# A change to a kernel

A Trainium2 kernel in raw Bass. Each change is traced through the code before it is run; then its result is given, and at the end why.

## The kernel

This version passes the check below. Parts that the changes do not touch are left out, as marked.

~~~python
import numpy as np
import concourse.bass as bass
import concourse.mybir as mybir
from contextlib import ExitStack
F32 = mybir.dt.float32
BF16 = mybir.dt.bfloat16
I32 = mybir.dt.int32
U32 = mybir.dt.uint32
U16 = mybir.dt.uint16
ALU = mybir.AluOpType
ACT = mybir.ActivationFunctionType
AX = mybir.AxisListType
def after(engine, sem, value):
    if not isinstance(value, int) or value > 0:
        engine.wait_ge(sem, value)
class Links:
    def __init__(self, engine, sem):
        self.engine, self.sem, self.base, self.at = engine, sem, 0, 0
    def inc(self, instruction):
        instruction.then_inc(self.sem, 1)
        self.at += 1
    def wait(self):
        self.engine.wait_ge(self.sem, self.base + self.at)
    def __call__(self, instruction):
        self.inc(instruction)
        self.wait()
# ... lines 27 to 47 left out
def build(nc, x, src, dst, etype, ew, weight, alpha, bias, w_self, gamma, beta, out):
    P = 128
    N, D = x.shape
    E = src.shape[0]
    BASES = weight.shape[0]
    TYPES = alpha.shape[0]
    N_BLOCKS = -(-N // P)
    N_PAD = N_BLOCKS * P
    LAST_ROWS = N - (N_BLOCKS - 1) * P
    CHUNKS = E // P
    EXTRA = N_BLOCKS - 1
    UNROLL = 8
    LEAD, SUM_BANKS = 4, 3
    STEPS = CHUNKS + EXTRA
    SPANS = -(-STEPS // P)
    NATC = -(-CHUNKS // P)
    NATW = NATC * P
    WHOLE = CHUNKS // P
    REST = CHUNKS - WHOLE * P
    GB = 7
    GROUPS = N_BLOCKS // GB
    GW = GB * P
    RING = GROUPS // 2
    HW = D + 1
    EPS = 1e-5
    SORT = 4
    GC = SORT * P
    GS = GC + EXTRA
    FULL = WHOLE // SORT
    LC = CHUNKS - FULL * GC
    LS = LC + EXTRA
    L_STEPS = FULL * GS + LS
    G_SPANS, L_SPANS = -(-GS // P), -(-LS // P)
    SLOTS = 32
    ORDER = list(range(FULL - 1)) + [FULL, FULL - 1]
    BEHIND = 4
    CREDIT = P
    HALF_SRC = N_BLOCKS // 2 * P
    PAD_KEY = float(np.array([8159 << 18], np.uint32).view(np.float32)[0])
    QT = 4
    LAG = EXTRA
    HELD = 16
    AHEAD_BLOCKS, AHEAD_AT, AHEAD_EVERY = 3, 18, 16
    NORM_AT = (8, 66, 76)
    BIAS_AT = 400
    row_scaled_at = [GB * (g + 1) + 15 for g in range(GROUPS - 3)] + [N_BLOCKS + k for k in (6, 11, 13)]
    row_summed_at = [GB * (g + 1) + 16 for g in range(GROUPS - 3)] + [N_BLOCKS + k for k in (10, 12, 14)]
    BATCH = 8
    EARLY = list(range(SLOTS + 4, SLOTS + 4 + 3 * 544, 3))
    FETCH_LEAD = 12
    BATCHES = len(EARLY) // BATCH
    STAGES = SLOTS // BATCH
# ... lines 100 to 109 left out
    def parts_of(t):
        return 5 if tasks[t][0] == "compare" else 2 if tasks[t][2] == 7 else 1
# ... lines 112 to 117 left out
    first_move = {keys_from + 2 * key_ops * (p + 1) + 10: p for p in range(n_pieces)}
    sort_from = keys_from + 2 * key_ops * n_pieces + 24
    move_at, at = {}, 0
    for t in moves:
        earlier = [u for u in compares if u < t]
        at = max(slot_end[tasks[t][5]] + 7, slot_end[earlier[-3]] + 1, at + 4)
# ... lines 124 to 129 left out
    turn_at = {}
    for m in range(2, SPANS):
        for part, at in enumerate((8, 12, 16, 20, 24)):
            turn_at[0, P * (m - 2) + at] = (part, 0, m)
    group_at, at = {}, table_at
# ... lines 135 to 142 left out
    ends_at = at + 8
    assert combine_at > 64 and ends_at + 100 < CHUNKS
    COUNTED = (0, 9, 13, GROUPS)
    c = ExitStack()
    with c:
        def sb(name, shape, dt=F32):
            return c.enter_context(nc.sbuf_tensor(name, shape, dt))
        def sem(name):
            return c.enter_context(nc.semaphore(name))
        def several(name, n):
            return [sem(f"{name}_{k}") for k in range(n)]
        def two(name):
            return several(name, 2)
        def dram(name, shape, dt=F32):
            return nc.dram_tensor(name, shape, dt, kind="Internal").ap()
        def sems(names):
            return [sem(n) for n in names.split()]
# ... lines 160 to 166 left out
        Y_FIRST = 2 * NATW + N_BLOCKS * HW
        rings = sb("rings", [P, SLOTS * HW])
# ... lines 169 to 194 left out
        ident, ones_sq, minus_p = (sb(n, [P, P]) for n in ("ident", "ones_sq", "minus_p"))
# ... lines 196 to 214 left out
        O = sb("O", [P, UNROLL, P])
# ... lines 216 to 223 left out
        end_i, end_f = work[:, 5760:5760 + SORT].bitcast(I32), work[:, 5792:5792 + NATC]
# ... lines 225 to 227 left out
        SUMS, AHEAD = 6, 3
# ... lines 229 to 234 left out
        HALF = GROUPS // 2
# ... lines 236 to 241 left out
        bank = [c.enter_context(nc.psum_tensor(f"bank{k}", [P, 512], F32)) for k in range(8)]
# ... lines 243 to 254 left out
        XS, RS = 4, 3
# ... lines 256 to 262 left out
        onehot_ready, step_summed, y_added = (several(n, 3) for n in ("onehot_ready", "step_summed", "y_added"))
# ... lines 264 to 266 left out
        reach_made, blocks_made, sel_made, rel_made, span_done = \
            sems("reach_made blocks_made sel_made rel_made span_done")
        ends_ready, ends_turned, row_loaded = sems("ends_ready ends_turned row_loaded")
# ... lines 270 to 277 left out
        block = c.enter_context(nc.Block())
        def several_words(engine, of, n):
            return nc.values_load_multi_w_load_instructions(
                of[0:1, n * HELD // 2:(n + 1) * HELD // 2], engines=(engine,), min_val=0, max_val=P * P - 1,
                skip_runtime_bounds_check_because="two block numbers below 128 are packed in a word")[1]
        def field(held, at):
            w = held[at % HELD // 2]
            return w >> 7 if at % 2 else w % P
        def rows_of(t, g, n=GB):
            return t[g * GW:g * GW + n * P, :].rearrange("(b p) f -> p b f", p=P)
        def y_group(g):
            return Y[:, g * (GB * HW):(g + 1) * (GB * HW)].rearrange("p (b f) -> p b f", f=HW)
        def flat(a, p):
            return a[:, pieces[p][0] * P:(pieces[p][-1] + 1) * P]
        def halves(a, p, d):
            y = d if d < 7 else d - 7
            v = flat(a, p).rearrange("p (n two s) -> p n two s", two=2, s=1 << y)
            return v[:, :, 0, :], v[:, :, 1, :]
        def like(a, p, d):
            y = d if d < 7 else d - 7
            n = len(pieces[p]) * P // 2
            return a[:, 0:n].rearrange("p (n s) -> p n s", s=1 << y)
        def node_group(g):
            return (g + GROUPS // 2) % GROUPS
        def rows_out(queue, g):
            n = node_group(g)
            if n == GROUPS - 1:
                queue.dma_start(rows_of(out, n, GB - 1), sums[g][:, 0:GB - 1, :]).then_inc(out_stored, 16)
                queue.dma_start(out[(N_BLOCKS - 1) * P:N, :], sums[g][0:LAST_ROWS, GB - 1, :]).then_inc(out_stored, 16)
            else:
                queue.dma_start(rows_of(out, n), sums[g]).then_inc(out_stored, 16)
        def group(g):
            return len(pieces[g]), (GC if g < FULL else LC), (GS if g < FULL else LS), g * GC, g * GS
        early_at = {n: r for r, n in enumerate(EARLY)}
        at_piece = {g: (sum(LC if h == FULL else GC for h in ORDER[:k]), sum(LS if h == FULL else GS for h in ORDER[:k]))
                    for k, g in enumerate(ORDER)}
        filled, landing_of, staging_of = [0] * SLOTS, [{}, {}, {}], {}
        for p in range(3):
            if p == 2:
                for r in range(len(EARLY)):
                    filled[r % SLOTS] += 16
                    staging_of[r] = filled[r % SLOTS]
            for n in range(CHUNKS):
                if p < 2 or n not in early_at:
                    filled[n % SLOTS] += 16
                    landing_of[p][n] = filled[n % SLOTS]
        def piece_of(n):
            return next(g for g in reversed(ORDER) if n >= at_piece[g][0])
        def key_unit(u):
            cols = slice(2 * u * P, min(2 * u + 2, NATC) * P)
            return slice(0, P if 2 * u < WHOLE else REST), cols
        def first_step(p, n):
            if p < 2:
                return n
            first, step = at_piece[piece_of(n)]
            return step + n - first
        def column(p, n):
            return n if p < 2 else piece_of(n) * GC + n - at_piece[piece_of(n)][0]
        def span_number(p, g, m):
            return m if p == 0 else SPANS + g * G_SPANS + m
        norm_ahead = {at + part: (g, part) for g, at in enumerate(NORM_AT) for part in range(GB if g < 2 else AHEAD_BLOCKS)}
        def self_of(b):
            return bank[(b + 1) % 2 if b < AHEAD_BLOCKS else 7][:, 0:D]
        def span_sources(p, g, m):
            tiles = NATC if p == 0 else len(pieces[g])
            return [(k, m - k) for k in range(2) if 0 <= m - k < tiles]
        @block.sync
        def _(sp):
            def tiles_in(to, of, loaded):
                full = WHOLE * P
                sp.dma_start(to[0:REST, full:NATW], of[full * P:E].rearrange("(p e) -> p e", e=P)).then_inc(loaded, 16)
                sp.dma_start(to[:, 0:full].rearrange("p (t e) -> p t e", e=P),
                             of[0:full * P].rearrange("(t p e) -> p t e", p=P, e=P)).then_inc(loaded, 16)
            def x_in(g):
                k = g % XS
                after(sp, x_used, g - XS + 1)
                if g == GROUPS - 1:
                    sp.dma_start(grp[k][:, 0:GB - 1, :], rows_of(x, g, GB - 1)).then_inc(x_or_early_loaded[k], 16)
                    sp.dma_start(grp[k][0:LAST_ROWS, GB - 1, :], x[(N_BLOCKS - 1) * P:N, :]).then_inc(x_or_early_loaded[k], 16)
                else:
                    sp.dma_start(grp[k], rows_of(x, g)).then_inc(x_or_early_loaded[k], 16)
# ... lines 359 to 376 left out
            def relay(p):
# ... lines 378 to 380 left out
                for n in range(CHUNKS + BEHIND):
# ... lines 382 to 396 left out
                    if 0 <= m < CHUNKS - SLOTS and (m % 2 or m == CHUNKS - SLOTS - 1):
# ... lines 398 to 401 left out
                        blk = field(held, at)
                        sp.wait_ge(step_summed[p], blk + (first_step(p, m) + 1))
                        sp.sem_inc(slot_free[p], 1 + m % 2)
            for p in range(2):
# ... lines 406 to 437 left out
        def _(pool):
            def rows_at(ap):
                return bass.IndirectOffsetOnAxis(ap=ap, axis=0)
# ... lines 441 to 444 left out
            pool.memset(zero[:, :], 0.0).then_inc(zero_made, 1)
            pool.memset(ring3[:, :, D:HW], 1.0).then_inc(ones_set, 1)
            need = [pool.value_load(dst[(g + 1) * GC * P - 1:(g + 1) * GC * P].unsqueeze(0), min_val=0, max_val=N - 1)
                    for g in range(piece_of(EARLY[-1]) + 1)]
# ... lines 449 to 456 left out
            for p in range(2):
                for k in range(RING):
                    pool.wait_ge(table_stored[k], 32 * (p + 1))
                if p == 0:
                    pool.wait_ge(edges_copied, -(-NATC // 4))
                for n in range(CHUNKS):
                    after(pool, slot_free[p], n - SLOTS + 1)
                    pool.indirect_dma_start(ring3[:, n % SLOTS, 0:D], None, tabs_d[p], rows_at(src_t[:, n:n + 1])) \
                        .then_inc(rows_gathered[n % SLOTS], 16)
            for r, n in enumerate(EARLY):
# ... lines 467 to 470 left out
                if r < SLOTS:
                    last = CHUNKS - 1 - (CHUNKS - 1 - r) % SLOTS
                    pool.wait_ge(step_summed[1], last + EXTRA + 1)
                elif r % BATCH == 0:
                    pool.wait_ge(early_stored[k % STAGES], 16 * (k // STAGES))
# ... lines 476 to 491 left out
        def _(pe):
            pe.wait_ge(consts_ready, 1)
            pe.wait_ge(first_onehots, 1)
            for j in range(NATC):
                mm = pe.matmul(bank[2][:, 0:N_BLOCKS], lo[:, j, :], hi[:, j, :], start=j == 0, stop=j == NATC - 1)
            mm.then_inc(hist_made, 1)
            pe.wait_ge(cum_ready, 1)
            pe.matmul(bank[3][:, 0:N_BLOCKS], upto, hist, start=True, stop=False)
            pe.matmul(bank[3][:, 0:N_BLOCKS], ones_sq[:, :], cumx, start=False, stop=True).then_inc(cum_made, 1)
            pe.transpose(bank[4][0:NATC, 0:P], first_f[:, 2, :], ident[:, :]).then_inc(ends_turned, 1)
            pe.wait_ge(src_cast, 1)
            for n, j0 in enumerate(range(0, NATC, 4)):
# ... lines 504 to 509 left out
            for k in range(len(COUNTED) - 1):
                a, b = COUNTED[k] * GB, COUNTED[k + 1] * GB
                pe.wait_ge(upto_ready, k + 1)
                pe.matmul(bank[2][:, a:b], shift, upto_n[:, a:b], start=True, stop=False)
                pe.matmul(bank[2][:, a:b], wrap, upto_x[:, a:b], start=False, stop=True).then_inc(before_made, 1)
            pe.matmul(bank[3][0:EXTRA, 0:1], upto_n[:, 0:EXTRA], last_p[:, :], start=True, stop=True) \
                .then_inc(before_made, 1)
            def key_move(p):
                a, b = pieces[p][0], pieces[p][-1] + 1
                pe.wait_ge(keys_made, p + 1)
                pe.wait_ge(load[3], 32)
                after(pe, moved, p)
                for of, to, made in ((nat_s, bank[6], moved_k), (nat_w, bank[7], moved_w)):
                    for j in range(a, b):
                        w = P if j < WHOLE else REST
                        tr = pe.transpose(to[:, (j - a) * P:(j - a) * P + w], of[0:w, j * P:(j + 1) * P],
                                          ident[0:w, 0:w])
                    tr.then_inc(made, 1)
            def move(t, which):
                p, before = tasks[t][1], tasks[t][5]
                a, to, made = (keys, bank[6], moved_k) if which == 0 else (wgts, bank[7], moved_w)
                if which == 0:
                    pe.wait_ge(tasks_done, before + 1)
                after(pe, moved, n_pieces + nth_move[t])
                v = flat(a, p)
                for q in range(len(pieces[p])):
                    tr = pe.transpose(to[:, q * P:(q + 1) * P], v[:, q * P:(q + 1) * P], ident[:, :])
                tr.then_inc(made, 1)
            def group_part(g, part):
                tiles = len(pieces[g])
                if part == 1:
                    pe.wait_ge(tasks_done, n_tasks)
                    pe.wait_ge(moved, n_pieces + len(moves))
                    pe.wait_ge(below_made, g + 1)
                    after(pe, turn_ready, g)
                    v = flat(keys, g)
                    for q in range(tiles):
                        tr = pe.transpose(bank[6][:, q * P:(q + 1) * P], v[:, q * P:(q + 1) * P], ident[:, :])
                    tr.then_inc(keys_turned, 1)
                elif part == 2:
                    pe.wait_ge(span_done, span_number(1, g, 0))
                    for q in range(tiles):
                        mm = pe.matmul(bank[3][0:EXTRA, 0:1], below[q], ones_sq[:, 0:1],
                                       start=q == 0, stop=q == tiles - 1)
                    mm.then_inc(chunks_counted, 1)
            def turn_part(p, part, g, m):
                n = span_number(p, g, m)
                sources = span_sources(p, g, m)
                chunk_rows = dst_a if p == 0 else src_a
                if part == 1:
                    pe.wait_ge(reach_made, n + 1)
                    after(pe, span_done, n)
                    pe.matmul(bank[3][:, 0:P], ones_sq[0:EXTRA, :], reach[0:EXTRA, :], start=True, stop=True) \
                        .then_inc(blocks_made, 1)
                elif part == 3:
                    pe.wait_ge(sel_made, n + 1)
                    mm = pe.matmul(bank[3][:, P:2 * P], minus_p[0:EXTRA, :], reach[0:EXTRA, :], start=True, stop=False)
                    for i, (k, q) in enumerate(sources):
                        mm = pe.matmul(bank[3][:, P:2 * P], chunk_rows[:, q * P:(q + 1) * P], sel[:, k, :],
                                       start=False, stop=i == len(sources) - 1)
                    if p:
                        v = flat(wgts, g)
                        for i, (k, q) in enumerate(sources):
                            mm = pe.matmul(bank[3][:, 2 * P:3 * P], v[:, q * P:(q + 1) * P], sel[:, k, :],
                                           start=i == 0, stop=i == len(sources) - 1)
                    mm.then_inc(rel_made, 1)
            def step(p, s, word_at, landing, o, to, width):
                if word_at % HELD == 0:
                    word[0] = several_words(mybir.EngineType.PE, words[p // 2], word_at // HELD)
                left = field(word[0], word_at)
                due = left + (landing + 1 - N_BLOCKS + CREDIT)
                slot = (due + (-CREDIT - 1) % SLOTS) % SLOTS
                if s == 0 or p == 2 and s % 2 == 0:
                    pe.wait_ge(onehot_ready[p], min(s + 2, STEPS if p < 2 else L_STEPS))
                elif s % 2 == 0:
                    pe.wait_ge(y_added[p], s - 1)
                pe.wait_ge(landed[p], due)
                pe.matmul(to[:, 0:width], O[:, o, :], rings[:, bass.ds(slot * HW, width)],
                          start=True, stop=True).then_inc(step_summed[p], 1)
            word = [None]
            pe.wait_ge(dst_ready, 1)
            pe.wait_ge(edges_copied, -(-NATC // 4))
            for m in range(2):
                for part in (1, 3):
                    turn_part(0, part, 0, m)
            for p in range(2):
                for s in range(STEPS if p == 0 else CHUNKS):
                    if s % P == 0 and p == 0:
                        pe.wait_ge(span_done, s // P + 1)
                    step(p, s, s, s, s % LEAD, bank[s % SUM_BANKS], D)
                    if p == 0 and s in first_move:
                        key_move(first_move[s])
                    if p * STEPS + s in move_at:
                        move(*move_at[p * STEPS + s])
                    if p and s in group_at:
                        group_part(*group_at[s])
                    if (p, s) in turn_at:
                        turn_part(p, *turn_at[p, s])
                    if p and s == ends_at:
                        pe.wait_ge(span_done, span_number(1, FULL, L_SPANS))
                        pe.transpose(bank[3][0:NATC, 0:P], end_f, ident[:, :]).then_inc(ends_turned, 1)
            def transposed(b):
                pe.wait_ge(h_written[1], b + 1)
                after(pe, ht_copied, b - 1)
                pe.transpose(bank[b % 2][:, 0:P], Y[:, b * HW:b * HW + D], ident[:, :]).then_inc(ht_made, 1)
            pe.wait_ge(wmat_made, 1)
            pe.wait_ge(span_done, span_number(1, FULL, L_SPANS))
            pe.wait_ge(small_loaded, 80)
            def edge_step(i):
                s = CHUNKS + i
                if s < STEPS:
                    pe.wait_ge(y_added[1], s - 1)
                    step(1, s, s, s, s % LEAD, bank[6 + i % 2], D)
            def typed_product(b, q):
                if q == 0:
                    pe.wait_ge(ht_copied, b + 1)
                if b:
                    pe.wait_ge(typed_by_act if q % 2 == 0 else typed_by_dve, 2 * (b - 1) + q // 2 + 1)
                pe.matmul(bank[2 + q][:, :], h_tr[:, b % 2, :],
                          wmat[:, q * QT:(q + 1) * QT, :].rearrange("p t f -> p (t f)"),
                          start=True, stop=True).then_inc(typed_made, 1)
            def self_product(b):
                after(pe, self_added, b)
                pe.matmul(self_of(b), h_tr[:, b % 2, :], wself, start=True, stop=True).then_inc(products_done, 1)
            for i in range(LAG):
                edge_step(i)
                b, k = divmod(i - AHEAD_AT, AHEAD_EVERY)
                if 0 <= b < AHEAD_BLOCKS:
                    if k == 0:
                        after(pe, self_added, b)
                        transposed(b)
                    elif k % 2 == 0 and k // 2 <= QT:
                        typed_product(b, k // 2 - 1)
                    elif k == 2 * QT + 2:
                        self_product(b)
            pe.wait_ge(self_added, AHEAD_BLOCKS)
            transposed(AHEAD_BLOCKS)
            pe.wait_ge(y_added[1], STEPS)
            for b in range(AHEAD_BLOCKS, N_BLOCKS):
                if b + 1 < N_BLOCKS:
                    transposed(b + 1)
                for q in range(QT):
                    typed_product(b, q)
                self_product(b)
            pe.wait_ge(ones_set, 1)
            s, base_n = 0, 0
            for g in ORDER:
                tiles, chunks, steps, _, _ = group(g)
                for j in range(steps):
                    step(2, s, g * G_SPANS * P + j, base_n + j, s % UNROLL, bank[s % UNROLL], HW)
                    s += 1
                base_n += chunks
        @block.scalar
        def _(act):
            def root(asked, given, n, a):
                act.wait_ge(asked, n)
                act.activation(a, a, ACT.Sqrt).then_inc(given, 1)
            def roots(phase, g):
                root(var_ready[phase], root_ready[phase], g + 1, rstd[:, g % 2, :])
            def normalised(phase, g, of):
                act.wait_ge(scales_ready[phase], g + 1)
                for b in range(GB):
                    t = act.activation(y_group(g)[:, b, 0:D], of[:, b, :], ACT.Relu,
                                       bias=nmr[:, g % 2, b:b + 1], scale=rstd[:, g % 2, b:b + 1])
                t.then_inc(h_written[phase], 1)
# ... lines 675 to 677 left out
            def src_copied(n):
                a = n * 4 * P
                w = min(4 * P, CHUNKS - a)
                act.wait_ge(edges_transposed, n + 1)
                act.copy(src_t[:, a:a + w], bank[n % 2][:, 0:w]).then_inc(edges_copied, 1)
            for g in range(GROUPS):
                roots(0, g)
                normalised(0, g, grp[g % XS])
                if g < -(-NATC // 4):
                    src_copied(g)
            act.wait_ge(zero_made, 1)
            for k in range(len(COUNTED) - 1):
                root(var_ready[0], root_ready[0], GROUPS + k + 1, dinv[:, COUNTED[k] * GB:COUNTED[k + 1] * GB])
                for g in range(COUNTED[k], COUNTED[k + 1]):
                    act.wait_ge(table_ready[0], g + 1)
                    act.copy(Y[:, g * GB * HW:(g + 1) * GB * HW], zero[:, 0:1].to_broadcast([P, GB * HW])) \
                        .then_inc(y_cleared, 1)
            def key_moved(p):
                a, w = pieces[p][0] * P, min(len(pieces[p]) * P, CHUNKS - pieces[p][0] * P)
                act.wait_ge(moved_k, p + 1)
                act.copy(keys[:, a:a + w], bank[6][:, 0:w])
                act.wait_ge(moved_w, p + 1)
                act.copy(wgts[:, a:a + w], bank[7][:, 0:w]).then_inc(moved, 1)
# ... lines 701 to 703 left out
            def moved_back(t):
                p = tasks[t][1]
                w = len(pieces[p]) * P
                act.wait_ge(moved_k, n_pieces + nth_move[t] + 1)
                act.copy(flat(keys, p), bank[6][:, 0:w])
                act.wait_ge(moved_w, n_pieces + nth_move[t] + 1)
                act.copy(flat(wgts, p), bank[7][:, 0:w]).then_inc(moved, 1)
# ... lines 711 to 735 left out
            def turned(b):
                act.wait_ge(ht_made, b + 1)
                after(act, products_done, b - 1)
                act.copy(h_tr[:, b % 2, :], bank[b % 2][:, 0:P]).then_inc(ht_copied, 1)
            def block_normalised(b):
                g, i = b // GB, b % GB
                if i == 0:
                    act.wait_ge(scales_ready[1], g + 1)
                act.activation(y_group(g)[:, i, 0:D], x1[g % SUMS][:, i, :], ACT.Relu, bias=nmr[:, g % 2, i:i + 1],
                               scale=rstd[:, g % 2, i:i + 1]).then_inc(h_written[1], 1)
            def res_in(g):
                after(act, res1_ready, g - AHEAD + 1)
                act.dma_start(xin[g % AHEAD], rows_of(xres[0], g)).then_inc(res0_loaded[g % AHEAD], 16)
            def typed_out(b):
                act.wait_ge(typed_by_act, 2 * b + 2)
                act.wait_ge(typed_by_dve, 2 * b + 2)
                act.dma_start(typed_d[b * P * TYPES:(b + 1) * P * TYPES, :].rearrange("(p t) f -> p (t f)", t=TYPES),
                              typed[b % 3].bitcast(I32)).then_inc(typed_stored[b % 3], 16)
            def sums_out(g):
                act.wait_ge(self_added, GB * (g + 1))
                after(act, sums_stored[g % 3], 16 * (g // 3))
                act.dma_start(rows_of(xres[1], g), x1[g % SUMS]).then_inc(sums_stored[g % 3], 16)
            for k in range(RS):
                act.wait_ge(res0_stored[k], 16 * ((GROUPS - k + RS - 1) // RS))
            act.wait_ge(span_done, span_number(1, FULL, L_SPANS))
            act.wait_ge(row_loaded, 32)
            for g in range(AHEAD):
# ... lines 763 to 821 left out
        def _(dve):
            link = Links(dve, dve_done)
            def wide(a, n=P):
                return a.unsqueeze(len(a.shape)).to_broadcast([*a.shape, n])
# ... lines 826 to 855 left out
            def bins(n):
                return iota_f[:, 0:n].unsqueeze(1).to_broadcast([P, NATC, n])
# ... lines 858 to 881 left out
            link(dve.scalar_tensor_tensor(end_mask[:, 1, :], end_mask[:, 1, :], mask_p[:, 1:2].bitcast(F32),
                                          end_mask[:, 0, :], ALU.mult, ALU.max))
            def pack_ends(p, of):
                after(dve, row_loaded, 16 * p)
                link(dve.tensor_tensor(end_t, of, end_mask[:, p, :], ALU.max))
                w2 = end_t.rearrange("t (n k) -> t n k", k=2)
                link(dve.scalar_tensor_tensor(end_w[:, :], w2[:, :, 1], float(P), w2[:, :, 0], ALU.mult, ALU.add))
                dve.sem_inc(ends_ready, 1)
            dve.wait_ge(ends_turned, 1)
            pack_ends(0, bank[4][0:NATC, 0:P])
            link.inc(dve.memset(keys[:, CHUNKS:NATW], PAD_KEY))
# ... lines 893 to 896 left out
            def count_rows(g):
                h = g % 3
                dve.wait_ge(dst_rows_loaded[h], 16 * GB * (g // 3 + 1))
                link(dve.tensor_tensor(cmp, drow[:, h, :, :], wide(node_f[:, g * GB:(g + 1) * GB]), ALU.is_le))
                link(dve.tensor_reduce(count[:, g * GB:(g + 1) * GB], cmp, AX.X, ALU.add))
                dve.sem_inc(rows_counted, 1)
            def statistics(phase, g, of, width):
                k = g % 2
                for b in range(GB):
                    t = dve.bn_stats(bns[:, k, b, :], of[:, b, 0:width])
                link(t)
                for b in range(GB):
                    t = dve.bn_aggr(mv[:, k, b, :], bns[:, k, b, :])
                link(t)
            def variances(phase, g):
                k = g % 2
                link(dve.tensor_scalar(rstd[:, k, :], mv[:, k, :, 1], EPS, None, ALU.add))
                dve.sem_inc(var_ready[phase], 1)
            def scales(phase, g):
                k = g % 2
                dve.wait_ge(root_ready[phase], g + 1)
                link(dve.reciprocal(rstd[:, k, :], rstd[:, k, :]))
                link(dve.scalar_tensor_tensor(nmr[:, k, :], mv[:, k, :, 0], -1.0, rstd[:, k, :], ALU.mult, ALU.mult))
                dve.sem_inc(scales_ready[phase], 1)
            def moments(g):
                k = g % XS
                if g == GROUPS - 1:
                    dve.wait_ge(x_or_early_loaded[k], 16 * (g // XS) + 32)
                else:
                    dve.wait_ge(x_or_early_loaded[k], 16 * (g // XS + 1))
                after(dve, h_written[0], g - 1)
                statistics(0, g, grp[k], D)
                variances(0, g)
            def residual(g):
                dve.wait_ge(h_written[0], g + 1)
                after(dve, res0_stored[g % RS], 16 * (g // RS))
                link(dve.scalar_tensor_tensor(grp[XS + g % RS], y_group(g)[:, :, 0:D], 1.0 / 3.0, grp[g % XS],
                                              ALU.mult, ALU.add))
                dve.sem_inc(x_used, 1)
                dve.sem_inc(res0_ready, 1)
# ... lines 937 to 964 left out
            def table(p, scale, first=0, end=GROUPS):
                for g in range(first, end):
                    after(dve, table_stored[g % RING], 16 * (2 * p + g // RING))
                    dve.tensor_tensor(grp[g % RING], y_group(g)[:, :, 0:D],
                                      wide(scale[:, g * GB:(g + 1) * GB]), ALU.mult).then_inc(table_ready[p], 1)
# ... lines 970 to 986 left out
            dve.wait_ge(y_cleared, GROUPS)
            dve.wait_ge(edges_copied, -(-NATC // 4))
            def sort_part(t, q):
                kind, p, k, d, move, before = tasks[t]
# ... lines 991 to 1030 left out
            def key_part(u, k):
                part, cols = key_unit(u)
                f, d, e = nat_s[part, cols], dst_a[part, cols], nat_e[part, cols].bitcast(I32)
                n = f.bitcast(I32)
                t = key_tmp[u % 2][part, 0:cols.stop - cols.start]
                if k == 0:
                    op = dve.tensor_scalar(t, f, -2.0, float(N_PAD - 1 + (1 << 13)), ALU.mult, ALU.add)
                elif k == 1:
                    op = dve.scalar_tensor_tensor(t, f, float(HALF_SRC), t, ALU.is_ge, ALU.mult)
                elif k == 2:
                    op = dve.scalar_tensor_tensor(n, f, 64.0, t, ALU.add, ALU.add)
                elif k == 3:
                    op = dve.tensor_single_scalar(n, n, 18, ALU.logical_shift_left)
                elif k == 4:
                    dve.wait_ge(load[2], 32)
                    op = dve.scalar_tensor_tensor(e, d, float(TYPES), e, ALU.mult, ALU.add)
                else:
                    op = dve.tensor_tensor(n, n, e, ALU.bitwise_or)
                link.inc(op)
                if k == key_ops - 1 and (u % 2 or 2 * u + 1 >= NATC):
                    link.wait()
                    dve.sem_inc(keys_made, 1)
            def combine(i):
# ... lines 1054 to 1064 left out
                if i == TYPES * BASES - 1:
                    link.wait()
                    dve.sem_inc(wmat_made, 1)
            def turn_part(p, part, g, m):
                n = span_number(p, g, m)
                sources = span_sources(p, g, m)
                if part == 0:
                    after(dve, rel_made, n)
                    link(dve.tensor_scalar(reach[0:EXTRA, :], iota_f[0:EXTRA, :], float(P * m), turn[0:EXTRA, 0:1],
                                           ALU.add, ALU.is_ge))
                    dve.sem_inc(reach_made, 1)
                elif part == 2:
                    dve.wait_ge(blocks_made, n + 1)
                    for k, _ in sources:
                        link.inc(dve.scalar_tensor_tensor(sel[:, k, :], iota_f[:, :], back[:, k:k + 1],
                                                          bank[3][:, 0:P], ALU.add, ALU.is_equal))
                    link(dve.tensor_scalar(spare[:, :], bank[3][0:1, 0:P], -1.0, float(N_BLOCKS), ALU.mult, ALU.add))
                    dve.sem_inc(sel_made, 1)
                    w2 = spare[:, :].rearrange("o (n k) -> o n k", k=2)
                    at = (m if p == 0 else g * G_SPANS + m) * P // 2
                    link(dve.scalar_tensor_tensor(words[p][0:1, at:at + P // 2], w2[:, :, 1], float(P), w2[:, :, 0],
                                                  ALU.mult, ALU.add))
                elif part == 4:
                    dve.wait_ge(rel_made, n + 1)
                    if p == 0:
                        link(dve.tensor_copy(rel_t[:, m * P:(m + 1) * P], bank[3][:, P:2 * P]))
                    else:
                        _, _, steps, _, base_s = group(g)
                        w = min(P, steps - m * P)
                        at = base_s + m * P
                        link.inc(dve.tensor_copy(rel_s[:, at:at + w], bank[3][:, P:P + w]))
                        link(dve.tensor_copy(w_s[:, at:at + w], bank[3][:, 2 * P:2 * P + w]))
                    dve.sem_inc(span_done, 1)
            def group_part(g, part):
                tiles, chunks, _, _, _ = group(g)
                w = tiles * P
                if part == 0:
                    kv, kn, kf = key_v[:, 0:w], key_n[:, 0:w], key_f[:, 0:w]
                    if g == 0:
                        link.inc(dve.tensor_scalar(edge_k, iota_f[:, 0:EXTRA], 1.0, float(P), ALU.add, ALU.mult))
                    link.inc(dve.tensor_scalar(kv, flat(keys_i, g), 18, (1 << 13) - 1, ALU.logical_shift_right,
                                               ALU.bitwise_and))
                    link(dve.tensor_single_scalar(kn, flat(keys_i, g), 31, ALU.logical_shift_right))
                    link(dve.tensor_scalar(kf, kv, -2.0, float(P - 1), ALU.mult, ALU.add))
                    link(dve.tensor_tensor(kf, kf, kn, ALU.mult))
                    link(dve.scalar_tensor_tensor(src_a[:, 0:w], kv, float(HALF_SRC - 64), kf, ALU.add, ALU.add))
                    for q in range(tiles):
                        link.inc(dve.tensor_scalar(below[q], edge_k, src_a[:, q * P + P - 1:q * P + P], None,
                                                   ALU.is_gt))
                    e = end_i[:, 0:tiles]
                    link(dve.tensor_copy(e, src_a[:, P - 1:w:P]))
                    link(dve.tensor_single_scalar(e, e, 7, ALU.arith_shift_right))
                    link(dve.tensor_copy(end_f[:, pieces[g][0]:pieces[g][-1] + 1], e))
                    dve.sem_inc(below_made, 1)
                elif part == 2:
                    dve.wait_ge(keys_turned, g + 1)
                    link.inc(dve.tensor_single_scalar(flat(keys_i, g), bank[6][:, 0:w].bitcast(I32), (1 << 18) - 1,
                                                      ALU.bitwise_and))
                elif part == 3:
                    dve.wait_ge(chunks_counted, g + 1)
                    link(dve.tensor_scalar(turn[0:EXTRA, :], bank[3][0:EXTRA, 0:1], float(chunks - 1),
                                           part_1[0:EXTRA, 0:1], ALU.min, ALU.add))
                    dve.sem_inc(turn_ready, 1)
            def ends_part(s):
                if s == ends_at + 8:
                    dve.wait_ge(ends_turned, 2)
                    pack_ends(1, bank[3][0:NATC, 0:P])
            def block_at(p, word_at, width):
                if word_at % HELD == 0:
                    word[0] = several_words(mybir.EngineType.DVE, words[p // 2], word_at // HELD)
                left = field(word[0], word_at)
                return base[:, bass.ds(left * -HW + Y_FIRST, width)]
            word = [None]
            for m in range(2):
                for part in (0, 2, 4):
                    turn_part(0, part, 0, m)
            for p in range(2):
                def onehot(s):
                    dve.tensor_scalar(O[:, s % LEAD, :], iota_f[:, :], rel_t[:, s:s + 1], None, ALU.is_equal) \
                        .then_inc(onehot_ready[p], 1)
                for s in range(LEAD):
                    onehot(s)
                def y_step(s, of):
                    y = block_at(p, s, D)
                    after(dve, y_added[p], s)
                    dve.tensor_tensor(y, y, of[:, 0:D], ALU.add).wait_op(step_summed[p], s + 1, "sem-ge") \
                        .then_inc(y_added[p], 1)
                    if s + LEAD < STEPS:
                        onehot(s + LEAD)
                for s in range(STEPS if p == 0 else CHUNKS):
                    y_step(s, bank[s % SUM_BANKS])
                    k = s - keys_from
                    if p == 0 and 0 <= k < 2 * key_ops * n_pieces and 2 * (k // (2 * key_ops)) + k % 2 < -(-NATC // 2):
                        key_part(2 * (k // (2 * key_ops)) + k % 2, k % (2 * key_ops) // 2)
                    if p == 0 and s > CHUNKS and (s - CHUNKS) % GB == 0:
                        table(1, dinv2, (s - CHUNKS) // GB - 1, (s - CHUNKS) // GB)
                    if 0 <= p * STEPS + s - sort_from < len(slots):
                        sort_part(*slots[p * STEPS + s - sort_from])
                    if p and 0 <= s - combine_at < TYPES * BASES:
                        combine(s - combine_at)
                    if p and s in group_at:
                        group_part(*group_at[s])
                    if (p, s) in turn_at:
                        turn_part(p, *turn_at[p, s])
                    if p:
                        ends_part(s)
                if p == 0:
                    dve.wait_ge(y_added[p], STEPS)
                    table(1, dinv2, GROUPS - 1, GROUPS)
            def second_norm(g, part):
                v = x1[g % SUMS]
                if part == 0:
                    dve.wait_ge(y_added[1], min(CHUNKS + GB * (g + 1), STEPS))
                    dve.wait_ge(res0_loaded[g % AHEAD], 16 * (g // AHEAD + 1))
                    if g >= SUMS:
                        dve.wait_ge(sums_stored[(g - SUMS) % 3], 16 * ((g - SUMS) // 3 + 1))
                    for i in range(GB):
                        t = dve.scalar_tensor_tensor(v[:, i, :], y_group(g)[:, i, 0:D],
                                                     dinv3[:, g * GB + i:g * GB + i + 1], xin[g % AHEAD][:, i, :],
                                                     ALU.mult, ALU.add)
                    link(t)
                    dve.sem_inc(res1_ready, 1)
                elif part == 1:
                    after(dve, h_written[1], GB * (g - 1))
                    statistics(1, g, v, D)
                elif part == 2:
                    variances(1, g)
                elif part == 4:
                    scales(1, g)
            def edge_step(i):
                y_step(CHUNKS + i, bank[6 + i % 2])
            def typed_copy(b, q):
                dve.wait_ge(typed_made, QT * b + q + 1)
                dve.tensor_copy(typed[b % 3][:, q * 512:(q + 1) * 512], bank[2 + q][:, :]).then_inc(typed_by_dve, 1)
            def self_sum(b):
                dve.wait_ge(products_done, b + 1)
                v = x1[b // GB % SUMS][:, b % GB, :]
                dve.tensor_tensor(v, v, self_of(b), ALU.add).then_inc(self_added, 1)
            for i in range(LAG):
                edge_step(i)
                if i in norm_ahead:
                    second_norm(*norm_ahead[i])
                b, k = divmod(i - AHEAD_AT, AHEAD_EVERY)
                if 0 <= b < AHEAD_BLOCKS:
                    if k in (5, 9):
                        typed_copy(b, k // 2 - 1)
# ... lines 1211 to 1222 left out
            def weighted(s):
                n = at_step[s]
                dve.tensor_scalar(O[:, s % UNROLL, :], iota_f[:, :], rel_s[:, n:n + 1], w_s[:, n:n + 1],
                                  ALU.is_equal, ALU.mult).then_inc(onehot_ready[2], 1)
            def last_scales(g, part):
# ... lines 1228 to 1250 left out
            def row_scaled(g):
                y = y_group(g)[:, :, 0:D]
                dve.wait_ge(scaled_rows, g + 1)
                link.inc(dve.tensor_tensor(y, y, rows[:, 0, :].unsqueeze(1).to_broadcast([P, GB, D]), ALU.mult))
            def row_sum(g):
                if g == 0:
                    dve.wait_ge(biased, GROUPS)
                dve.tensor_tensor(sums[g], sums[g], y_group(g)[:, :, 0:D], ALU.add).then_inc(out_by_dve, 1)
            def last_norm(b):
                link.wait()
# ... lines 1261 to 1263 left out
                    if b == row_scaled_at[g]:
                        row_scaled(g)
                    if b == row_summed_at[g]:
                        row_sum(g)
                if 1 <= b <= N_BLOCKS:
                    link.inc(dve.bn_aggr(last_mv[:, b - 1, :], last_bns[:, b - 1, :]))
                if b < N_BLOCKS:
                    link.inc(dve.bn_stats(last_bns[:, b, :], Y_blocks[:, b, 0:D]))
            for s in range(UNROLL):
                weighted(s)
            s = 0
            for g in ORDER:
                for j in range(group(g)[2]):
                    y = block_at(2, g * G_SPANS * P + j, HW)
                    after(dve, y_added[2], s)
                    dve.tensor_tensor(y, y, bank[s % UNROLL][:, 0:HW], ALU.add) \
                        .wait_op(step_summed[2], s + 1, "sem-ge").then_inc(y_added[2], 1)
                    if s + UNROLL < L_STEPS:
                        weighted(s + UNROLL)
                    if s >= BIAS_AT and (s - BIAS_AT) % 40 == 0 and (s - BIAS_AT) // 40 < GROUPS:
                        n = (s - BIAS_AT) // 40
                        if n == 0:
                            dve.wait_ge(s_loaded, 16 * GROUPS)
                        dve.tensor_tensor(sums[n], sums[n], rows[:, 1, :].unsqueeze(1).to_broadcast([P, GB, D]),
                                          ALU.add).then_inc(biased, 1)
                    if g == ORDER[-1] and j > GC:
                        last_norm(j - GC - 1)
                    s += 1
            dve.wait_ge(y_added[2], L_STEPS)
            for b in range(N_BLOCKS - 2, row_summed_at[-1] + 1):
                last_norm(b)
_INS = ["x", "src", "dst", "edge_type_16", "edge_weight", "L1_gnn_weight", "L1_gnn_alpha", "L1_gnn_bias",
        "L1_gnn_w_self", "L1_gnn_ln_gamma", "L1_gnn_ln_beta"]
def kernel(**inputs):
# ... lines 1298 to 1301 left out
    for name in _INS:
        a = np.ascontiguousarray(inputs[name])
        arrays[f"in_{name}"] = a
        args.append(nc.dram_tensor(f"in_{name}", a.shape, mybir.dt.from_np(a.dtype), kind="ExternalInput").ap())
    x = args[0]
    o = nc.dram_tensor("out_0", x.shape, F32, kind="ExternalOutput").ap()
# ... lines 1308 to 1311 left out
~~~

## The check

Each version is built for the chip and then run in the instruction-level simulator with its race detector on. The run must end, and the outputs must be finite and agree with the reference within bounds. A version can fail by a data race, a semaphore race, a deadlock, NaN or inf, wrong values, a read of memory that it has not written, or a refusal by the build. The simulator fills memory that was never written with NaN and refuses most reads of bytes that still belong to an earlier tile.

## Change 1, to the kernel above

~~~diff
--- before.py
+++ after.py
@@ -338,6 +338,13 @@
         norm_ahead = {at + part: (g, part) for g, at in enumerate(NORM_AT) for part in range(GB if g < 2 else AHEAD_BLOCKS)}
         def self_of(b):
             return bank[(b + 1) % 2 if b < AHEAD_BLOCKS else 7][:, 0:D]
+        def paired(p, s):
+            return p != 1 or s < CHUNKS // 2 * 2
+        def summed_at(p, s):
+            return s + 2 - s % 2 if paired(p, s) else s + 1
+        def sum_of(p, s):
+            k, at = s // 2, s % 2 * 2 * P
+            return bank[k % SUM_BANKS][:, at:at + D] if p < 2 else bank[k % UNROLL][:, at:at + HW]
         def span_sources(p, g, m):
             tiles = NATC if p == 0 else len(pieces[g])
             return [(k, m - k) for k in range(2) if 0 <= m - k < tiles]
@@ -579,13 +586,26 @@
                 left = field(word[0], word_at)
                 due = left + (landing + 1 - N_BLOCKS + CREDIT)
                 slot = (due + (-CREDIT - 1) % SLOTS) % SLOTS
-                if s == 0 or p == 2 and s % 2 == 0:
+                if s % 2 == 0:
                     pe.wait_ge(onehot_ready[p], min(s + 2, STEPS if p < 2 else L_STEPS))
-                elif s % 2 == 0:
-                    pe.wait_ge(y_added[p], s - 1)
                 pe.wait_ge(landed[p], due)
-                pe.matmul(to[:, 0:width], O[:, o, :], rings[:, bass.ds(slot * HW, width)],
-                          start=True, stop=True).then_inc(step_summed[p], 1)
+                mm = pe.matmul(to, O[:, o, :], rings[:, bass.ds(slot * HW, width)], start=True, stop=True)
+                if not paired(p, s):
+                    mm.then_inc(step_summed[p], 1)
+                elif s % 2:
+                    mm.then_inc(step_summed[p], 2)
+            def among(p, s):
+                if p == 0 and s in first_move:
+                    key_move(first_move[s])
+                if p * STEPS + s in move_at:
+                    move(*move_at[p * STEPS + s])
+                if p and s in group_at:
+                    group_part(*group_at[s])
+                if (p, s) in turn_at:
+                    turn_part(p, *turn_at[p, s])
+                if p and s == ends_at:
+                    pe.wait_ge(span_done, span_number(1, FULL, L_SPANS))
+                    pe.transpose(bank[3][0:NATC, 0:P], end_f, ident[:, :]).then_inc(ends_turned, 1)
             word = [None]
             pe.wait_ge(dst_ready, 1)
             pe.wait_ge(edges_copied, -(-NATC // 4))
@@ -596,18 +616,12 @@
                 for s in range(STEPS if p == 0 else CHUNKS):
                     if s % P == 0 and p == 0:
                         pe.wait_ge(span_done, s // P + 1)
-                    step(p, s, s, s, s % LEAD, bank[s % SUM_BANKS], D)
-                    if p == 0 and s in first_move:
-                        key_move(first_move[s])
-                    if p * STEPS + s in move_at:
-                        move(*move_at[p * STEPS + s])
-                    if p and s in group_at:
-                        group_part(*group_at[s])
-                    if (p, s) in turn_at:
-                        turn_part(p, *turn_at[p, s])
-                    if p and s == ends_at:
-                        pe.wait_ge(span_done, span_number(1, FULL, L_SPANS))
-                        pe.transpose(bank[3][0:NATC, 0:P], end_f, ident[:, :]).then_inc(ends_turned, 1)
+                    step(p, s, s, s, s % LEAD, sum_of(p, s), D)
+                    if not paired(p, s):
+                        among(p, s)
+                    elif s % 2:
+                        among(p, s - 1)
+                        among(p, s)
             def transposed(b):
                 pe.wait_ge(h_written[1], b + 1)
                 after(pe, ht_copied, b - 1)
@@ -619,7 +633,7 @@
                 s = CHUNKS + i
                 if s < STEPS:
                     pe.wait_ge(y_added[1], s - 1)
-                    step(1, s, s, s, s % LEAD, bank[6 + i % 2], D)
+                    step(1, s, s, s, s % LEAD, bank[6 + i % 2][:, 0:D], D)
             def typed_product(b, q):
                 if q == 0:
                     pe.wait_ge(ht_copied, b + 1)
@@ -656,7 +670,7 @@
             for g in ORDER:
                 tiles, chunks, steps, _, _ = group(g)
                 for j in range(steps):
-                    step(2, s, g * G_SPANS * P + j, base_n + j, s % UNROLL, bank[s % UNROLL], HW)
+                    step(2, s, g * G_SPANS * P + j, base_n + j, s % UNROLL, sum_of(2, s), HW)
                     s += 1
                 base_n += chunks
         @block.scalar
@@ -1147,12 +1161,12 @@
                 def y_step(s, of):
                     y = block_at(p, s, D)
                     after(dve, y_added[p], s)
-                    dve.tensor_tensor(y, y, of[:, 0:D], ALU.add).wait_op(step_summed[p], s + 1, "sem-ge") \
+                    dve.tensor_tensor(y, y, of, ALU.add).wait_op(step_summed[p], summed_at(p, s), "sem-ge") \
                         .then_inc(y_added[p], 1)
                     if s + LEAD < STEPS:
                         onehot(s + LEAD)
                 for s in range(STEPS if p == 0 else CHUNKS):
-                    y_step(s, bank[s % SUM_BANKS])
+                    y_step(s, sum_of(p, s))
                     k = s - keys_from
                     if p == 0 and 0 <= k < 2 * key_ops * n_pieces and 2 * (k // (2 * key_ops)) + k % 2 < -(-NATC // 2):
                         key_part(2 * (k // (2 * key_ops)) + k % 2, k % (2 * key_ops) // 2)
@@ -1192,7 +1206,7 @@
                 elif part == 4:
                     scales(1, g)
             def edge_step(i):
-                y_step(CHUNKS + i, bank[6 + i % 2])
+                y_step(CHUNKS + i, bank[6 + i % 2][:, 0:D])
             def typed_copy(b, q):
                 dve.wait_ge(typed_made, QT * b + q + 1)
                 dve.tensor_copy(typed[b % 3][:, q * 512:(q + 1) * 512], bank[2 + q][:, :]).then_inc(typed_by_dve, 1)
@@ -1276,8 +1290,8 @@
                 for j in range(group(g)[2]):
                     y = block_at(2, g * G_SPANS * P + j, HW)
                     after(dve, y_added[2], s)
-                    dve.tensor_tensor(y, y, bank[s % UNROLL][:, 0:HW], ALU.add) \
-                        .wait_op(step_summed[2], s + 1, "sem-ge").then_inc(y_added[2], 1)
+                    dve.tensor_tensor(y, y, sum_of(2, s), ALU.add) \
+                        .wait_op(step_summed[2], summed_at(2, s), "sem-ge").then_inc(y_added[2], 1)
                     if s + UNROLL < L_STEPS:
                         weighted(s + UNROLL)
                     if s >= BIAS_AT and (s - BIAS_AT) % 40 == 0 and (s - BIAS_AT) // 40 < GROUPS:
~~~

### Trace

1. The diff, hunk by hunk.
 - New helpers `paired`, `summed_at` and `sum_of`: steps 2k and 2k+1 share `bank[k % 3]` (passes 0, 1) or `bank[k % 8]` (pass 2), at columns 0 and 256.
 - `step` on PE: the `y_added[p] >= s - 1` wait is removed. Every even step now waits `onehot_ready[p]`. `step_summed` rises by 2 on the odd matmul, or by 1 if unpaired.
 - `among`: the side work of an even step moves after its odd partner.
 - `edge_step` (PE and DVE): only the slice `[:, 0:D]` moves to the caller.
 - Pass 2 on PE takes `sum_of(2, s)`.
 - DVE `y_step` and the pass 2 add wait for `summed_at` and read `sum_of`.

2. Shapes. `typed_product` writes QT*D columns into a 512-column bank with QT = 4, so D = 128 and HW = 129. The second half of a pair covers columns 256..383, or 256..384 in pass 2. Both lie inside 512 fp32, so one bank holds a pair and each matmul stays in one bank. The DVE add has one PSUM input and one SBUF input, which is legal.

3. Parity. `paired(0, s)` and `paired(2, s)` are always true. If STEPS or L_STEPS were odd, the last even step would never be announced and DVE would hang. The sizes are not printed. `COUNTED = (0, 9, 13, GROUPS)` requires GROUPS > 13; N_BLOCKS is a multiple of 7 and below 128, so GROUPS = 14 (N_BLOCKS = 98, EXTRA = 97) is the natural fit. `s < CHUNKS // 2 * 2` has a purpose only with odd CHUNKS, for example 3125 (E = 400000). Then STEPS = 3222, FULL = 6 and L_STEPS = 3125 + 7*97 = 3804, all even. These are inferred sizes, consistent with `EARLY` and `ORDER`; parity remains a residual doubt.

4. Semaphore counts with those sizes. Pass 0: steps 0, 1 give 2, and `summed_at` is 2 for both; steps 3220, 3221 give 3222. Pass 1: step 3123 brings 3124; step 3124 is unpaired, adds 1, and its add waits 3125; edge step 3125 waits 3126. DVE's `edge_step` runs with `p` left at 1, so `paired` is false there too. Pass 2: 3802, 3803 end at 3804. The counts agree.

5. Is a bank overwritten while DVE still reads it, now that the `y_added` wait is gone? Take pass 0, s = 6: pair 3 goes to bank 0, last read by adds 0 and 1. PE waits `onehot_ready >= 8`, meaning `onehot(7)`, issued after `y_step(3)`. That step stands behind `after(dve, y_added[p], s)` with s = 3, so adds 0..2 had completed by semaphore before `onehot(7)`. Generally `onehot(s+1)` lies behind `y_added >= s - 3`, which covers adds through s-4, while the bank needs add s-5. The ordering rests on a semaphore, not merely on queue order.

6. In pass 2, s = 16 reuses bank 0 from steps 0, 1. The wait of 18 names `weighted(17)`, issued after add 9, which followed `y_added[2] >= 9`. Adds 0 and 1 are covered.

7. Does PE write one half while DVE reads the other, a bank collision? Both adds of a pair wait for 2k+2, which fires on the odd matmul, and PE's matmuls complete in program order according to the Trainium skill's TensorE page. Nothing writes that bank until three or eight pairs later. Also, `start=True` on the second half clears `has_written` bits over the bank but not data, as the PSUM page states; neither half accumulates, so the first half survives.

8. `O` slots. `onehot(s+4)` overwrites slot s % 4 behind add s, whose attached wait needs the pair's increment, so matmul s has finished. For reads, an even step waits for both slots. An odd edge step, say 3125, has `y_added[1] >= 3124`, hence add 3123, issued after `onehot(3126)`; moreover step 3124 waited `onehot_ready >= 3126`. Covered.

9. Can PE and DVE starve each other? PE at even s needs `onehot(s+1)`, behind add s-3, whose pair (s-4, s-3) is already issued. In pass 2 it needs add s-7, whose pair is (s-8, s-7). The odd matmul has only the `landed` wait. No cycle.

10. `landed` through the relay (partly left out). SP waits `step_summed >= blk + first_step + 1` for chunk m only after it has handled landings through m + BEHIND = m + 4. If that step is even, its count appears only after the odd partner, which needs chunk m or m+1 at most. The landing of m+1 is therefore ahead of the wait in the printed loop order. Gathers reuse slots 32 chunks later, far beyond one step. Pool's wait `last + EXTRA + 1` falls in the unpaired edge steps, at 3191 or above.

11. `among`. For `turn_at` at 8, 12, 16, 20, 24: PE's part 1 at 12 now follows step 13, and DVE needs it at 16. Step 12 needs `onehot(13)`, behind add 9, which DVE passes before blocking at 16. PE in part 1 needs `reach_made` from DVE after step 8, whose pair 8, 9 is done. `move`, `key_move` and the end transpose keep their order; each slips by one step, and a DVE blocked after step j has already issued `onehot(j+4)`. No wait is dropped in the move. `sort_part` itself is left out.

12. Pass boundaries. Pass 1 starts only after DVE's `y_added[0] >= STEPS`, since its one-hots come later. In pass 2, bank j is first written at step 2j instead of j, behind at least as large an `onehot_ready` wait, so the typed and self products there are no less protected. Unpaired step 3124 uses bank 1562 % 3 = 2; `typed_product` reaches bank 2 at edge step 20, after `y_added[1] >= 3144`. Banks 6 and 7 keep the explicit edge wait.

13. `then_inc(step_summed[p], 2)` on a matmul: the skill's key constraints list 1 for compute semaphores. The passing code's `sp.sem_inc(slot_free[p], 1 + m % 2)` adds 2, but on a sequencer instruction. The Trainium skill shows no refusal of 2 by the builder, so some doubt stays; all waits compare with >=.

14. Forecast: no fault follows from the printed lines. The riskiest new access is the PSUM rewrite without the `y_added` wait, closed by `after(dve, y_added[p], s)` ahead of each one-hot. Remaining doubts are the inferred even step counts (a hang otherwise) and the increment of 2. A pass is expected.

Verdict before the run: it passes the check (chance of passing: 84 in 100).

### Result

The version passed the check. It also gave the right result on a Trainium2 chip.

## Why change 1 passed

A near version deadlocked:

~~~text
DeadlockException: Deadlock detected!
simulate(): machine quiescent with 11 timeline(s) still parked — deadlock:
  Core 0: ACT waits for DVE, DVE waits for PE, PE waits for ACT.
  Core 0: ACT is stuck at I-281148 (DMACopy, kernel.py:738): table_ready_1 (Sem150) is 6 and must be >= 7. DVE I-334725 (TensorTensor, kernel.py:976) would add 1, but comes 2 instructions after I-334712, where DVE is stuck; 7 more instructions would add to it.
[cut]
~~~

From that version to this one:

~~~diff
--- before.py
+++ after.py
@@ -595,4 +595,16 @@
                 elif s % 2:
                     mm.then_inc(step_summed[p], 2)
+            def among(p, s):
+                if p == 0 and s in first_move:
+                    key_move(first_move[s])
+                if p * STEPS + s in move_at:
+                    move(*move_at[p * STEPS + s])
+                if p and s in group_at:
+                    group_part(*group_at[s])
+                if (p, s) in turn_at:
+                    turn_part(p, *turn_at[p, s])
+                if p and s == ends_at:
+                    pe.wait_ge(span_done, span_number(1, FULL, L_SPANS))
+                    pe.transpose(bank[3][0:NATC, 0:P], end_f, ident[:, :]).then_inc(ends_turned, 1)
             word = [None]
             pe.wait_ge(dst_ready, 1)
@@ -606,15 +618,9 @@
                         pe.wait_ge(span_done, s // P + 1)
                     step(p, s, s, s, s % LEAD, sum_of(p, s), D)
-                    if p == 0 and s in first_move:
-                        key_move(first_move[s])
-                    if p * STEPS + s in move_at:
-                        move(*move_at[p * STEPS + s])
-                    if p and s in group_at:
-                        group_part(*group_at[s])
-                    if (p, s) in turn_at:
-                        turn_part(p, *turn_at[p, s])
-                    if p and s == ends_at:
-                        pe.wait_ge(span_done, span_number(1, FULL, L_SPANS))
-                        pe.transpose(bank[3][0:NATC, 0:P], end_f, ident[:, :]).then_inc(ends_turned, 1)
+                    if not paired(p, s):
+                        among(p, s)
+                    elif s % 2:
+                        among(p, s - 1)
+                        among(p, s)
             def transposed(b):
                 pe.wait_ge(h_written[1], b + 1)
~~~

Pairing moves one signal: the add of an even step s waits for `summed_at(p, s)`, that is s + 2, and only the odd matmul runs `mm.then_inc(step_summed[p], 2)`. Before change 1, the add of s needed s + 1, so side work placed straight after step s could not withhold it.

The near version kept that placement. PE could then stand in side work between the two halves of a pair, with the pair not yet signalled. Its message shows the cycle: ACT is stuck at a DMACopy needing `table_ready_1` at 7. The DVE TensorTensor that would raise it comes two instructions after the stuck I-334712. That fits an add, its `onehot` and then `table(1, dinv2, ...)`. The seventh table follows step CHUNKS + 49, even if CHUNKS is odd. PE waits for ACT, likely at `after(pe, moved, ...)` in a move; the message does not name that instruction.

The two versions differ only in where `among` runs. Under `elif s % 2:` it runs after the odd matmul, for s - 1 and then s, so no side wait falls inside a pair and both adds can proceed. Bank reuse is held separately: in passes 0 and 1 the wait `onehot_ready >= s + 2` lies behind `y_added[p] >= s - 3`, and in pass 2 behind `y_added[2] >= s - 7`. These rules come from the code and the message. The near version on a chip: not run.

The trace in hindsight. The forecast was right. Steps 5 and 9 hold: the one-hot wait orders bank reuse, and PE's matmuls do not starve DVE. Step 11 reached the decisive placement only in part. It found no harm in the delayed side work, but did not say that side work inside a pair would hold back the even add, nor follow the ACT and table route.

Step 11 is too broad in "each slips by one step": work at an odd step, and at an unpaired one, still runs between its own step and the next; only paired even-step work slips. In step 3, only the rounding `// 2 * 2` points to odd CHUNKS; the test itself also keeps pass 1's edge steps unpaired when CHUNKS is even.

Steps 10 and 11 rested partly on left-out `relay` and `sort_part` lines, and step 3 on inferred sizes. The result settles that no needed signal was lost to parity and that the increment of 2 was accepted, on this chip run too.

To carry over. When two matmuls come to share one completion signal, check that no work stands between them on the issuing queue whose cross-engine waits depend, directly or through other engines, on the first result's consumer, since that consumer now depends on the second matmul.
